# A change to a kernel

A Trainium2 kernel in Tile for eight cores. Each change is traced through the code before it is run; then its result is given, and at the end why.

## The inputs

From the reference program:

~~~python
kernel_name = 'mk_seq_postln_d1_jaxref_r4_ce2c85'
~~~

The reference program's inputs, by name, type and shape, before any split over the cores:

~~~text
L0_attn_x: bfloat16 [1, 4096, 256]
L0_attn_W_in: bfloat16 [1024, 256]
L0_attn_W_conv: bfloat16 [512, 1, 4]
L0_attn_b_conv: bfloat16 [512]
L0_attn_W_dt: bfloat16 [512, 512]
L0_attn_b_dt: bfloat16 [512]
L0_attn_W_B: bfloat16 [16, 512]
L0_attn_W_C: bfloat16 [16, 512]
L0_attn_A_log: bfloat16 [512, 16]
L0_attn_W_out: bfloat16 [256, 512]
L0_ffn_router_weight: bfloat16 [32, 256]
L0_ffn_e_score_bias: bfloat16 [32]
L0_ffn_gate_up_proj: bfloat16 [32, 256, 256]
L0_ffn_down_proj: bfloat16 [32, 256, 128]
L0_ffn_shared_gate_w: bfloat16 [256, 256]
L0_ffn_shared_up_w: bfloat16 [256, 256]
L0_ffn_shared_down_w: bfloat16 [256, 256]
~~~

## The kernel

This version passes the check below.

~~~python
from contextlib import nullcontext
import ml_dtypes
import numpy as np
from concourse import mybir
import concourse.bass as bass
F = mybir.dt.float32
B = mybir.dt.bfloat16
ALU = mybir.AluOpType
AF = mybir.ActivationFunctionType
GROUPS = [list(range(8))]
NJ = 4
ALL = ("core_a", "core_b", "hbm")
def input_shard_spec():
    return {"L0_ffn_gate_up_proj": (ALL, None, None), "L0_ffn_down_proj": (ALL, None, None)}
def _consts():
    k = np.arange(128)
    ident = np.eye(128, dtype=np.float32)
    ysel = np.zeros((128, 4, 32), np.float32)
    for g in range(4):
        ysel[:, g, :] = (8 * g + k[:, None] // 16) == np.arange(32)[None, :]
    sel = np.zeros((128, 8, 128), np.float32)
    for g in range(8):
        sel[:, g, :] = (k[:, None] % 64) == (8 * g + k[None, :] // 16)
    mask = np.ones((8, NJ), np.float32)
    mask[0, 0] = 0.0
    return ident, ysel.reshape(128, -1), sel.reshape(128, -1).astype(ml_dtypes.bfloat16), mask
def _weave(main, sides):
    live = [[g, at, rate, 0.0] for g, at, rate in sides]
    for i, _ in enumerate(main):
        for s in live:
            if i >= s[1] and s[0] is not None:
                s[3] += s[2]
                while s[3] >= 1.0 and s[0] is not None:
                    s[3] -= 1.0
                    if next(s[0], "end") == "end":
                        s[0] = None
    rest = [s[0] for s in live if s[0] is not None]
    while rest:
        rest = [g for g in rest if next(g, "end") != "end"]
class _InOrder:
    def __init__(self, tc, eng):
        self.tc, self.eng, self.on = tc, eng, False
    def __getattr__(self, name):
        fn = getattr(self.eng, name)
        def call(*a, **k):
            r = fn(*a, **k)
            if self.on:
                self.tc.keep_in_program_order(r)
            return r
        return call
def kernel(tc, ins, outs):
    nc = tc.nc
    V, G, S, P = (_InOrder(tc, e) for e in (nc.vector, nc.gpsimd, nc.scalar, nc.tensor))
    Y = nc.sync
    I = {k.replace("L0_", ""): v for k, v in ins.items()}
    x = I["attn_x"]
    out = outs[0]
    ident_c, ysel_c, sel_c, mask_c = _consts()
    ident_d = nc.inline_tensor(ident_c, name="c_ident")
    ysel_d = nc.inline_tensor(ysel_c, name="c_ysel")
    sel_d = nc.inline_tensor(sel_c, name="c_sel")
    mask_d = nc.inline_tensor(mask_c, name="c_mask")
    with (
        tc.sbuf_pool(name="w", bufs=1) as wp,
        tc.sbuf_pool(name="st", bufs=2) as st,
        tc.sbuf_pool(name="fr", bufs=1) as fr,
        tc.sbuf_pool(name="sc", bufs=3) as sc,
        tc.sbuf_pool(name="bk", bufs=1) as bk,
        tc.psum_pool(name="py", bufs=1) as py,
        tc.psum_pool(name="pd", bufs=2) as pd,
        tc.psum_pool(name="pm", bufs=4) as pm,
        tc.psum_pool(name="pa", bufs=1) as pa,
    ):
        wz = wp.tile([128, 128], B, name="wz")
        V.memset(wz[:], 0.0)
        wu = py.tile([128, 128], F, name="wu", tag="yp")
        for _ in range(40):
            P.matmul(wu[:], wz[:], wz[:], start=True, stop=True)
        identf = wp.tile([128, 128], F, name="identf")
        S.dma_start(out=identf[:], in_=ident_d[:])
        win_n = st.tile([128, 4, 256], B, name="win_n", tag="gn", bufs=2)
        wi = I["attn_W_in"][:, :].rearrange("(c p) h -> p c h", p=128)
        S.dma_start(out=win_n[:], in_=wi[:, 0:4])
        warm = wp.tile([128, 1], F, name="warm")
        S.activation(warm[:], wz[:, 0:1], AF.Tanh)
        pid = Y.partition_id()
        xn = wp.tile([128, NJ, 256], B, name="xn")
        x4 = x[0].rearrange("(j r p) h -> r p j h", j=NJ, r=8)
        xsrc = x4[bass.ds(pid, 1)].rearrange("a p j h -> (a p) j h")
        Y.dma_start(out=xn[:, 0:1], in_=xsrc[:, 0:1])
        xh = wp.tile([NJ, 3, 256], B, name="xh")
        xf = x[0]
        xm = xf.rearrange("(m i) h -> m i h", i=128)[:, 125:128, :]
        Y.dma_start(out=xh[1:NJ], in_=xm[bass.ds(pid + 7, 3, 8)])
        Y.dma_start(out=xh[0:1], in_=xf[bass.ds(((pid + 7) % 8) * 128 + 125, 3), :].unsqueeze(0))
        mk = wp.tile([NJ, 1], F, name="mk")
        Y.dma_start(out=mk[:], in_=mask_d[bass.ds(pid, 1), :].rearrange("a p -> p a"))
        Y.dma_start(out=xn[:, 1:NJ], in_=xsrc[:, 1:NJ])
        wconv = wp.tile([128, 4, 4], B, name="wconv")
        S.dma_start(out=wconv[:], in_=I["attn_W_conv"][:, 0, :].rearrange("(b p) k -> p b k", p=128))
        wdt_n = st.tile([128, 4, 512], B, name="wdt_n", tag="gn4", bufs=1)
        S.dma_start(out=wdt_n[:], in_=I["attn_W_dt"][:, :].rearrange("(c p) h -> p c h", p=128))
        brow = wp.tile([1, 2, 512], B, name="brow")
        Y.dma_start(out=brow[:, 0, :], in_=I["attn_b_conv"][:].unsqueeze(0))
        Y.dma_start(out=brow[:, 1, :], in_=I["attn_b_dt"][:].unsqueeze(0))
        wbc_n = st.tile([32, 512], B, name="wbc_n", bufs=1)
        Y.dma_start(out=wbc_n[0:16, :], in_=I["attn_W_B"][:, :])
        Y.dma_start(out=wbc_n[16:32, :], in_=I["attn_W_C"][:, :])
        alog = wp.tile([8, 128], B, name="alog")
        al = I["attn_A_log"][:, :].flatten().rearrange("(b s a q) -> s b a q", b=4, s=8, a=2)
        for a_ in range(2):
            Y.dma_start(out=alog[4 * a_:4 * a_ + 4, :], in_=al[bass.ds(pid, 1), :, a_, :].rearrange("s b q -> (s b) q"))
        sel = wp.tile([128, 8, 128], B, name="sel")
        Y.dma_start(out=sel[:], in_=sel_d[:, :].rearrange("p (g m) -> p g m", g=8))
        winz_n = st.tile([128, 4, 256], B, name="winz_n", tag="gn", bufs=2)
        Y.dma_start(out=winz_n[:], in_=wi[:, 4:8])
        ident = wp.tile([128, 128], B, name="ident")
        V.tensor_copy(ident[:], identf[:])
        ev = [0]
        def evac(dst, src):
            ev[0] += 1
            if ev[0] % 2:
                V.tensor_copy(dst, src)
            else:
                S.copy(dst, src)
        def tbank():
            return pm.tile([128, 8, 128], B, name="tb", tag="mm")
        winT = wp.tile([128, 2, 2, 512], B, name="winT")
        def prep_win(half, src):
            t = tbank()
            for k in range(2):
                for c in range(4):
                    P.transpose(t[:, 4 * k + c, :], src[:, c, 128 * k:128 * k + 128], ident[:])
            t = t[:].rearrange("p (k c) m -> p k c m", k=2)
            o = winT[:, half].rearrange("p k (c m) -> p k c m", c=4)
            S.copy(o[:, :, 0:2], t[:, :, 0:2])
            (S.copy if half else V.tensor_copy)(o[:, :, 2:4], t[:, :, 2:4])
        xT = wp.tile([128, 2, NJ, 131], B, name="xT")
        def prep_x(j0, j1):
            t = tbank()
            for j in range(j0, j1):
                for k in range(2):
                    P.transpose(t[:, 4 * k + j, :], xn[:, j, 128 * k:128 * k + 128], ident[:])
            V.tensor_copy(xT[:, :, j0:j1, 3:131], t[:].rearrange("p (k j) m -> p k j m", k=2)[:, :, j0:j1])
        prep_x(0, 1)
        prep_win(0, win_n)
        def widen(parts):
            t = pm.tile([128, 4, 128], F, name="tw", tag="mm")
            for slot, part in enumerate(parts):
                n = part.shape[0]
                P.matmul(t[:, slot, :], part, ident[0:n, :], start=True, stop=True)
            return t
        V.tensor_scalar(xh[:], xh[:], mk[:], None, ALU.mult)
        for k in range(2):
            t = widen([xh[:, i, 128 * k:128 * k + 128] for i in range(3)])
            evac(xT[:, k, :, 0:3], t[:, 0:3, 0:NJ].rearrange("p i j -> p j i"))
        wcf = wp.tile([128, 4, 4], F, name="wcf")
        V.tensor_copy(wcf[:], wconv[:])
        dg = wp.tile([128, 4, 4, 128], B, name="dg")
        for b in range(4):
            for k in range(4):
                (V if k < 2 else G).tensor_scalar(dg[:, b, k, :], ident[:], wcf[:, b, k:k + 1], None, ALU.mult)
        wdtT = wp.tile([128, 4, 512], B, name="wdtT")
        wbcT = wp.tile([128, 4, 2, 8, 16], B, name="wbcT")
        def prep_front():
            for cc in range(2):
                t = tbank()
                for c2 in range(2):
                    for o in range(4):
                        ci = 2 * cc + c2
                        P.transpose(t[:, 4 * c2 + o, :], wdt_n[:, o, 128 * ci:128 * ci + 128], ident[:])
                evac(wdtT[:, 2 * cc:2 * cc + 2, :].rearrange("p c (o m) -> p (c o) m", o=4), t[:])
            t = widen([wbc_n[:, 128 * c:128 * c + 128] for c in range(4)])
            for i in range(2):
                (V.tensor_copy if i else S.copy)(wbcT[:, :, i], t[:, 0:4, 16 * i:16 * i + 16].unsqueeze(2).to_broadcast([128, 4, 8, 16]))
        V.tensor_scalar(brow[:, 1, :], brow[:, 1, :], 2.0, None, ALU.mult)
        ones1 = wp.tile([1, 128], B, name="ones1")
        V.memset(ones1[:], 1.0)
        mhalf = wp.tile([128, 1], F, name="mhalf")
        V.memset(mhalf[:], -0.5)
        aneg = wp.tile([128, 8], F, name="aneg")
        def prep_late():
            t = widen([alog[:]])
            S.activation(aneg[:], t[:, 0, 0:8], AF.Exp)
            V.tensor_scalar(aneg[:], aneg[:], -1.0, None, ALU.mult)
        last = {"hC": None, "exp": None, "silu": None}
        def after(ins):
            return tc.issue_after(ins) if ins is not None else nullcontext()
        recvs, bcs = [], []
        def front(j):
            xi2 = fr.tile([128, 2, 4, 131], B, name="xi2", tag="xi2")
            xi_hi, xi_lo = xi2[:, 0], xi2[:, 1]
            for b2 in range(2):
                ps = pm.tile([128, 2, 256], F, name="xi_ps", tag="mm")
                for b in range(2):
                    bb = 2 * b2 + b
                    for k in range(2):
                        P.matmul(ps[:, b, 0:131], winT[:, 0, k, 128 * bb:128 * bb + 128], xT[:, k, j, :],
                                 start=(k == 0), stop=(k == 1))
                S.copy(xi_hi[:, 2 * b2:2 * b2 + 2, :], ps[:, :, 0:131])
                V.tensor_tensor(xi_lo[:, 2 * b2:2 * b2 + 2, :], ps[:, :, 0:131], xi_hi[:, 2 * b2:2 * b2 + 2, :], ALU.subtract)
            yield
            if j == 0:
                prep_x(1, NJ)
                prep_front()
            ca = pm.tile([128, 4, 128], F, name="ca", tag="mm")
            for b in range(4):
                P.matmul(ca[:, b, :], brow[:, 0, 128 * b:128 * b + 128], ones1[:], start=True, stop=False)
                for q, xi in enumerate((xi_hi, xi_lo)):
                    for k in range(4):
                        P.matmul(ca[:, b, :], dg[:, b, k, :], xi[:, b, k:k + 128], start=False, stop=(q == 1 and k == 3))
            if j == 0:
                for _ in range(30):
                    P.matmul(wu[:], wz[:], wz[:], start=True, stop=True)
            th = fr.tile([128, 4, 128], F, name="th", tag="xi2")
            with after(last["exp"] if j == 1 else None):
                S.activation(th[:], ca[:], AF.Tanh, scale=0.5)
            yield
            u2 = fr.tile([128, 4, 128], F, name="u2")
            V.scalar_tensor_tensor(u2[:], th[:], 1.0, ca[:], ALU.add, ALU.mult)
            uh = fr.tile([128, 4, 128], B, name="uh")
            ul = fr.tile([128, 4, 128], B, name="ul")
            V.tensor_copy(uh[:], u2[:])
            (G if j else V).tensor_tensor(ul[:], u2[:], uh[:], ALU.subtract)
            yield
            dtp = pm.tile([128, 4, 128], F, name="dtp", tag="mm")
            for b in range(4):
                P.matmul(dtp[:, b, :], brow[:, 1, 128 * b:128 * b + 128], ones1[:], start=True, stop=False)
                for q, uu in enumerate((uh, ul)):
                    for c in range(4):
                        P.matmul(dtp[:, b, :], wdtT[:, c, 128 * b:128 * b + 128], uu[:, c, :], start=False, stop=(q == 1 and c == 3))
            pay = fr.tile([128, 2, 4, 128], F, name="pay")
            pays = fr.tile([128, 2, 4, 128], B, name="pays")
            S.activation(pay[:, 0], dtp[:], AF.Softplus, scale=0.5)
            S.copy(pays[:, 0], pay[:, 0])
            bcp = pm.tile([128, 2, 128], F, name="bcp", tag="mm")
            for i in range(2):
                for q, uu in enumerate((uh, ul)):
                    for c in range(4):
                        P.matmul(bcp[:, i, :], wbcT[:, c, i].rearrange("p d n -> p (d n)"), uu[:, c, :], start=(q == 0 and c == 0), stop=(q == 1 and c == 3))
            bcm = fr.tile([128, 2, 128], F, name="bcm")
            S.copy(bcm[:], bcp[:])
            yield
            V.scalar_tensor_tensor(pay[:, 1], u2[:], 0.125, pay[:, 0], ALU.mult, ALU.mult)
            (G if j else V).tensor_tensor(pays[:, 1], pay[:, 0], pays[:, 0], ALU.subtract)
            yield
            made[j] = (pay, pays, bcm)
            if j == 0:
                prep_late()
            yield
        made = {}
        recvw = fr.tile([128, 8, 128], F, name="recvw")
        def send(j):
            pay, pays, bcm = made.pop(j)
            rdt = fr.tile([128, 8, 128], B, name="rdt", bufs=2)
            rw = recvw[64 * (j % 2):64 * (j % 2) + 64]
            bce = fr.tile([128, 8, 256], F, name="bce", bufs=2)
            with tc.collective(replica_groups=GROUPS, shared_outs=[rdt[:], rw, bce[:]], sems=3, stream="f") as cc:
                s0, s1, s2 = cc.sems
                rr = "R (S p) b f -> S (b p) R f"
                n2 = cc.remote_dma_broadcast_einops(rw, pay[:, 1], remote_sem=s2, rearrange=rr)
                n0 = 0
                for q in range(2):
                    n0 += cc.remote_dma_broadcast_einops(rdt[64 * q:64 * q + 64], pays[:, q], remote_sem=s0, rearrange=rr)
                n1 = cc.remote_dma_broadcast_einops(bce[:], bcm[:].rearrange("p i f -> p (i f)"), remote_sem=s1, repeat="R p f -> S p R f")
                cc.wait_inc(s2, n2, acquire=[rw])
                cc.wait_inc(s0, n0, acquire=[rdt[:]])
                cc.wait_inc(s1, n1, acquire=[bce[:]])
            recv = (rdt, rw)
            recvs.append(recv)
            bcs.append(bce)
            yield
        hl = [wp.tile([128, 8], F, name=f"hl{i}") for i in range(2)]
        yrs = []
        UNITS = [(j, (0, 1)) for j in range(NJ)]
        PIECES = [(u, g, hf) for u, (j, hfs) in enumerate(UNITS) for g in (0, 4, 1, 5, 2, 6, 3, 7) for hf in hfs]
        def load(i):
            u, g, hf = PIECES[i]
            rdt, rw = recvs[UNITS[u][0]]
            rr = slice(4 * hf, 4 * hf + 4)
            dB = sc.tile([128, 512], F, name="dB", bufs=7)
            src = rw[8 * g:8 * g + 8, rr, :].rearrange("p r f -> p (r f)")
            Y.dma_start(out=dB[:], in_=src.unsqueeze(1).to_broadcast([8, 16, 512]))
            ps = pd.tile([128, 512], F, name="sp")
            P.matmul(ps[:], sel[:, g, :], rdt[:, rr, :].rearrange("p r f -> p (r f)"), start=True, stop=True)
            dA = sc.tile([128, 512], F, name="dA", bufs=7)
            ac = 4 * (g % 2) + g // 2
            last["exp"] = S.activation(dA[:], ps[:], AF.Exp, scale=aneg[:, ac:ac + 1]).ins
            return dA, dB
        def on_pool(i):
            return i >= 16 and i % 4 == 3
        def mul(i, dB):
            u, g, hf = PIECES[i]
            d1 = dB[:].rearrange("p (r f) -> p r f", r=4)
            bc = bcs[UNITS[u][0]][:].rearrange("p r (k f) -> p r k f", k=2)
            (G if on_pool(i) else V).tensor_tensor(d1, d1, bc[:, 4 * hf:4 * hf + 4, 0, :], ALU.mult)
        ysel = wp.tile([128, 4, 32], F, name="ysel")
        Y.dma_start(out=ysel[:], in_=ysel_d[:, :].rearrange("p (a m) -> p a m", m=32))
        def scan():
            n = len(PIECES)
            ahead = [load(i) for i in range(5)]
            for i in range(4):
                if i < 2 or on_pool(i):
                    mul(i, ahead[i][1])
            hcs, due, batches = [], [], []
            for i, (u, g, hf) in enumerate(PIECES):
                j, hfs = UNITS[u]
                nt = 64 * len(hfs)
                rr = slice(4 * hf, 4 * hf + 4)
                if i + 5 < n:
                    ahead.append(load(i + 5))
                if i + 4 < n and on_pool(i + 4):
                    mul(i + 4, ahead[i + 4][1])
                if i + 2 < n and not on_pool(i + 2):
                    mul(i + 2, ahead[i + 2][1])
                dA, dB = ahead[i]
                if g == 0 and hf == hfs[0]:
                    yp = py.tile([128, 512], F, name="yp", tag="yp")
                    ysb = sc.tile([64, 8, nt], F, name="ysb", tag="ysb", bufs=1)
                if hf == hfs[0]:
                    init = hl[(u + 1) % 2][:, g:g + 1] if u else 0.0
                h = sc.tile([128, 512], F, name="h", bufs=3)
                V.tensor_tensor_scan(h[:], dA[:], dB[:], init, ALU.mult, ALU.add)
                init = h[:, 511:512]
                bc = bcs[j][:].rearrange("p r (k f) -> p r k f", k=2)
                hC = sc.tile([128, 512], F, name="hC", bufs=6)
                last["hC"] = G.tensor_tensor(hC[:].rearrange("p (r f) -> p r f", r=4), h[:].rearrange("p (r f) -> p r f", r=4), bc[:, rr, 1, :], ALU.mult).ins
                if hf == hfs[-1] and u < len(UNITS) - 1:
                    G.tensor_copy(hl[u % 2][:, g:g + 1], h[:, 511:512])
                hcs.append((g, hf, hC))
                if i % 4 == 3:
                    batches.append((i + (1 if i < n - 1 else 0), yp, hcs))
                    hcs = []
                if batches and i == batches[0][0]:
                    reduce(*batches.pop(0)[1:])
                if due and i == due[0][0]:
                    due.pop(0)[1]()
                if g == 7 and hf == hfs[-1]:
                    ends = unit_end(u, yp, ysb)
                    due += [(i + 1, ends[0]), (i + 2, ends[1])]
                yield
            for _, fn in due:
                fn()
        def reduce(yp, hcs):
            for g_, hf_, hC_ in hcs:
                r0 = 64 * hf_ + 32 * (g_ // 4)
                P.matmul(yp[r0:r0 + 32, :], ysel[:, g_ % 4, :], hC_[:], start=(g_ % 4 == 0), stop=(g_ % 4 == 3))
        def unit_end(u, yp, ysb):
            def copy():
                S.copy(ysb[:, 0:4, :], yp[0:64, :].rearrange("p (r f) -> p r f", r=4))
                S.copy(ysb[:, 4:8, :], yp[64:128, :].rearrange("p (r f) -> p r f", r=4))
            def send():
                yr = bk.tile([128, 4, 128], F, name="yr", tag="yr", bufs=1)
                with tc.collective(replica_groups=GROUPS, shared_outs=[yr[:]], sems=1, stream="y") as cc:
                    (s0,) = cc.sems
                    n0 = cc.remote_dma_broadcast_einops(yr[:], ysb[:], remote_sem=s0, rearrange="R (b p) S f -> S (R p) b f", sizes={"p": 16})
                    cc.wait_inc(s0, n0, acquire=[yr[:]])
                yrs.append(yr)
            return copy, send
        wall = [wp.tile([128, 8, 768], B, name=f"wall{e}") for e in range(4)]
        wsh = wp.tile([128, 2, 768], B, name="wsh")
        woutT = wp.tile([128, 4, 256], B, name="woutT")
        rT = wp.tile([128, 2, 128], B, name="rT")
        ebias = wp.tile([128, 32], F, name="ebias")
        def prep_moe():
            gn = st.tile([128, 4, 2, 256], B, name="gn", tag="gn4", bufs=1)
            Y.dma_start(out=gn[:], in_=I["ffn_gate_up_proj"][:, :, :].rearrange("e (c p) h -> p e c h", p=128))
            dn = st.tile([128, 4, 2, 128], B, name="dn", tag="gn", bufs=2)
            Y.dma_start(out=dn[:], in_=I["ffn_down_proj"][:, :, :].rearrange("e (c p) i -> p e c i", p=128))
            prep_win(1, winz_n)
            wout_n = st.tile([128, 2, 512], B, name="wout_n", tag="gn", bufs=2)
            Y.dma_start(out=wout_n[:], in_=I["attn_W_out"][:, :].rearrange("(c p) h -> p c h", p=128))
            rt_n = st.tile([32, 256], B, name="rt_n", bufs=1)
            Y.dma_start(out=rt_n[:], in_=I["ffn_router_weight"][:, :])
            ebias_b = st.tile([128, 32], B, name="ebias_b", bufs=1)
            Y.dma_start(out=ebias_b[:], in_=I["ffn_e_score_bias"][:].partition_broadcast(128))
            sd_n = st.tile([128, 2, 256], B, name="sd_n", tag="wbc_n", bufs=1)
            Y.dma_start(out=sd_n[:], in_=I["ffn_shared_down_w"][:, :].rearrange("(c p) h -> p c h", p=128))
            own = st.tile([128, 4, 768], B, name="own", bufs=1)
            yield
            def own_copy(e):
                t = tbank()
                for c in range(2):
                    for k in range(2):
                        P.transpose(t[:, 2 * c + k, :], gn[:, e, c, 128 * k:128 * k + 128], ident[:])
                    P.transpose(t[:, 4 + c, :], dn[:, e, c, :], ident[:])
                S.copy(own[:, e, :], t[:, 0:6, :].rearrange("p q m -> p (q m)"))
            def own_send(e):
                with after(last["hC"]), tc.collective(replica_groups=GROUPS, shared_outs=[wall[e][:]], sems=1, stream=f"w{e}") as cc:
                    (s0,) = cc.sems
                    n0 = cc.remote_dma_broadcast_einops(wall[e][:], own[:, e, :], remote_sem=s0, repeat="R p f -> S p R f")
                    cc.wait_inc(s0, n0, acquire=[wall[e][:]])
            own_copy(0)
            own_send(0)
            yield
            own_copy(1)
            yield
            own_copy(2)
            yield
            own_copy(3)
            own_send(1)
            yield
            sg_n = st.tile([128, 2, 2, 256], B, name="sg_n", tag="gn4", bufs=1)
            Y.dma_start(out=sg_n[:, 0], in_=I["ffn_shared_gate_w"][:, :].rearrange("(c p) h -> p c h", p=128))
            Y.dma_start(out=sg_n[:, 1], in_=I["ffn_shared_up_w"][:, :].rearrange("(c p) h -> p c h", p=128))
            t = tbank()
            for b in range(4):
                for c in range(2):
                    P.transpose(t[:, 2 * b + c, :], wout_n[:, c, 128 * b:128 * b + 128], ident[:])
            S.copy(woutT[:].rearrange("p b (c m) -> p (b c) m", c=2), t[:])
            t = widen([rt_n[:, 128 * k:128 * k + 128] for k in range(2)])
            S.copy(rT[:], t[:, 0:2, :])
            V.tensor_copy(ebias[:], ebias_b[:])
            for _ in range(5):
                yield
            own_send(2)
            yield
            t = tbank()
            for i in range(2):
                for c in range(2):
                    for k in range(2):
                        P.transpose(t[:, 4 * i + 2 * c + k, :], sg_n[:, c, i, 128 * k:128 * k + 128], ident[:])
            S.copy(wsh[:, :, 0:512], t[:].rearrange("p (e q) m -> p e (q m)", e=2))
            t = tbank()
            for i in range(2):
                for c in range(2):
                    P.transpose(t[:, 2 * i + c, :], sd_n[:, c, 128 * i:128 * i + 128], ident[:])
            S.copy(wsh[:, :, 512:768], t[:, 0:4, :].rearrange("p (e q) m -> p e (q m)", e=2))
            yield
            yield
            own_send(3)
            yield
        def ln_stats(r, nt):
            stt = bk.tile([nt, 6], F, name="bst", tag="bst")
            V.bn_stats(stt[:], r[:])
            mv = bk.tile([nt, 2], F, name="bmv", tag="bmv")
            V.bn_aggr(mv[:], stt[:])
            ve = bk.tile([nt, 1], F, name="ve", tag="ve")
            V.tensor_scalar(ve[:], mv[:, 1:2], 1e-5, None, ALU.add)
            rs = bk.tile([nt, 1], F, name="rs", tag="rs")
            G.tensor_tensor(rs[:], ve[:], mhalf[0:nt], ALU.pow)
            return mv, rs
        def ln_apply(r, st_, o):
            mv, rs = st_
            V.tensor_scalar(o[:], r[:], mv[:, 0:1], rs[:], ALU.subtract, ALU.mult)
        def back_z(u):
            j, hfs = UNITS[u]
            nt = 64 * len(hfs)
            xTu = xT[:, :, j, 3:131]
            zp = pm.tile([128, 4, nt], F, name="zp", tag="mm")
            for b in range(4):
                for k in range(2):
                    P.matmul(zp[:, b, :], winT[:, 1, k, 128 * b:128 * b + 128], xTu[:, k], start=(k == 0), stop=(k == 1))
            tz = bk.tile([128, 4, nt], F, name="tz", tag="tz", bufs=1)
            S.activation(tz[:], zp[:], AF.Tanh, scale=0.5)
            yield
            sz = st.tile([128, 4, nt], F, name="sz", tag="gn", bufs=2)
            V.scalar_tensor_tensor(sz[:], tz[:], 1.0, zp[:], ALU.add, ALU.mult)
            szs[u] = sz
            yield
        szs = {}
        def back(u):
            j, hfs = UNITS[u]
            nt = 64 * len(hfs)
            xnu = xn[:, j, :]
            final = u == len(UNITS) - 1
            yr, sz = yrs[u], szs[u]
            g2 = bk.tile([128, 4, nt], F, name="g2", tag="tz", bufs=1)
            V.tensor_tensor(g2[:], yr[:], sz[:], ALU.mult)
            gh = bk.tile([128, 4, nt], B, name="gh", tag="gh")
            gl = bk.tile([128, 4, nt], B, name="gl", tag="gl")
            S.copy(gh[:], g2[:])
            yield
            V.tensor_tensor(gl[:], g2[:], gh[:], ALU.subtract)
            op = pm.tile([nt, 256], F, name="op", tag="mm")
            n = 0
            for gg in (gh, gl):
                for b in range(4):
                    P.matmul(op[:], gg[:, b, :], woutT[:, b, :], start=(n == 0), stop=(n == 7))
                    n += 1
            yield
            r = bk.tile([nt, 256], F, name="r", tag="r", bufs=2)
            V.scalar_tensor_tensor(r[:], op[:], 0.5, xnu, ALU.mult, ALU.add)
            ln1 = ln_stats(r, nt)
            yield
            yield
            x1 = bk.tile([nt, 256], F, name="x1", tag="x1", bufs=2)
            ln_apply(r, ln1, x1)
            xtp = pm.tile([128, 2, nt], F, name="xtp", tag="mm")
            for k in range(2):
                P.transpose(xtp[:, k, :], x1[:, 128 * k:128 * k + 128], identf[0:nt, 0:nt])
            xth = bk.tile([128, 2, nt], B, name="xth", tag="xth", bufs=2)
            xtl = bk.tile([128, 2, nt], B, name="xtl", tag="xtl", bufs=2)
            yield
            S.copy(xth[:], xtp[:])
            yield
            V.tensor_tensor(xtl[:], xtp[:], xth[:], ALU.subtract)
            lgw = pm.tile([nt, 128], F, name="lg", tag="mm")
            lg = lgw[:, 0:32]
            n = 0
            for xx in (xth, xtl):
                for k in range(2):
                    P.matmul(lgw[:], xx[:, k, :], rT[:, k, :], start=(n == 0), stop=(n == 3))
                    n += 1
            yield
            ORDER = (0, 1, 2, 3, 4, 5, 6, 7, 8)
            live = {}
            def stage_a(i):
                q = ORDER[i]
                ne = 4 if q < 8 else 2
                W = wall[q // 2][:, 4 * (q % 2):4 * (q % 2) + 4] if q < 8 else wsh
                gp = pm.tile([128, 4, nt], F, name="gp", tag="mm")
                up = pm.tile([128, 4, nt], F, name="up", tag="mm")
                for c, pt in enumerate((gp, up)):
                    for e in range(ne):
                        for k in range(2):
                            o_ = 256 * c + 128 * k
                            P.matmul(pt[:, e, :], W[:, e, o_:o_ + 128], xth[:, k, :], start=(k == 0), stop=(k == 1))
                if final and i >= 3:
                    tu = sc.tile([128, 2, 4, nt], B, name="tul", tag="hC", bufs=6)
                else:
                    tu = bk.tile([128, 3, 4, nt], B, name="tu", bufs=3)
                S.activation(tu[:, 0, 0:ne], gp[:, 0:ne], AF.Silu if final else AF.Copy)
                if not final:
                    S.activation(tu[:, 2, 0:ne], gp[:, 0:ne], AF.Tanh, scale=0.5)
                    S.activation(tu[:, 1, 0:ne], up[:, 0:ne], AF.Copy, scale=0.5)
                elif final and i > 3 and i % 2:
                    V.tensor_copy(tu[:, 1, 0:ne], up[:, 0:ne])
                else:
                    S.copy(tu[:, 1, 0:ne], up[:, 0:ne])
                live[i] = (q, ne, W, tu)
            def stage_w(i):
                q, ne, W, tu = live[i]
                if q < 8:
                    (G if i % 4 else V).tensor_tensor(tu[:, 1], tu[:, 1], wbc[:, q], ALU.mult)
            def stage_m(i):
                q, ne, W, tu = live[i]
                V.tensor_tensor(tu[:, 0, 0:ne], tu[:, 0, 0:ne], tu[:, 1, 0:ne], ALU.mult)
                if not final:
                    V.tensor_tensor(tu[:, 2, 0:ne], tu[:, 2, 0:ne], tu[:, 0, 0:ne], ALU.mult)
            def stage_c(i):
                q, ne, W, tu = live.pop(i)
                halves = (0,) if final else (0, 2)
                for v in halves:
                    for e in range(ne):
                        P.matmul(acc[:], tu[:, v, e, :], W[:, e, 512:768], start=(i == 0 and v == 0 and e == 0),
                                 stop=(i == 8 and v == halves[-1] and e == ne - 1))
            def small(name, w=1):
                return bk.tile([nt, w], F, name=name, tag=name, bufs=2)
            mx = small("mx")
            V.reduce_max(mx[:], lg, axis=mybir.AxisListType.X)
            nmx = small("nmx")
            V.tensor_scalar(nmx[:], mx[:], -1.0, None, ALU.mult)
            pe_ = small("pe_", 32)
            sm = small("sm")
            S.activation(pe_[:], lg, AF.Exp, bias=nmx[:], accum_out=sm[:])
            stage_a(0)
            yield
            rc = small("rc")
            V.reciprocal(rc[:], sm[:])
            co = small("co", 32)
            V.scalar_tensor_tensor(co[:], pe_[:], rc[:], ebias[0:nt, :], ALU.mult, ALU.add)
            t8 = small("t8", 8)
            V.max(t8[:], co[:])
            ws = small("ws", 32)
            wsum = small("wsum")
            V.scalar_tensor_tensor(ws[:], co[:], t8[:, 5:6], pe_[:], ALU.is_ge, ALU.mult, accum_out=wsum[:])
            V.tensor_scalar(wsum[:], wsum[:], rc[:], 1e-12, ALU.mult, ALU.max)
            rw = small("rw")
            V.reciprocal(rw[:], wsum[:])
            wb = bk.tile([nt, 32], B, name="wb", tag="wb")
            V.tensor_scalar(wb[:], ws[:], rw[:], rc[:], ALU.mult, ALU.mult)
            stage_a(1)
            if final:
                stage_a(2)
                stage_a(3)
            yield
            wtp = pm.tile([32, nt], B, name="wtp", tag="mm")
            P.transpose(wtp[:], wb[:], ident[0:nt, 0:nt])
            wt = bk.tile([32, nt], B, name="wt", tag="wt")
            S.copy(wt[:], wtp[:])
            wbc = st.tile([128, 8, 4, 128], B, name="wbc", tag="own", bufs=1)
            def spread(q):
                wps = pm.tile([128, 4, nt], F, name="wps", tag="mm")
                for r_ in range(4):
                    ex = 4 * (4 * (q % 2) + r_) + q // 2
                    P.matmul(wps[:, r_, :], ident[0:32, ex:ex + 1].to_broadcast([32, 128]), wt[:], start=True, stop=True)
                return wps
            if not final:
                stage_a(2)
            yield
            acc = pa.tile([nt, 256], F, name="acc", tag="acc")
            if final:
                for i in range(4, 9):
                    stage_a(i)
                    yield
                for i in range(9):
                    stage_m(i)
                    q, ne, W, tu = live[i]
                    if q < 8:
                        wps = spread(q)
                        V.tensor_tensor(tu[:, 0], tu[:, 0], wps[:], ALU.mult)
                    stage_c(i)
                    yield
            else:
                for q in range(8):
                    S.copy(wbc[:, q], spread(q)[:])
                    if q in (2, 4):
                        stage_w(q // 2 - 1)
                    if q % 2:
                        yield
                for i in range(9):
                    stage_m(i)
                    stage_c(i)
                    if i + 3 < 9:
                        stage_a(i + 3)
                    if i + 2 < 9:
                        stage_w(i + 2)
                    yield
            r2 = bk.tile([nt, 256], F, name="r2", tag="r", bufs=2)
            V.tensor_tensor(r2[:], acc[:], x1[:], ALU.add)
            ln2 = ln_stats(r2, nt)
            yield
            yield
            o = bk.tile([nt, 256], B, name="o", tag="o")
            ln_apply(r2, ln2, o)
            yield
            og = st.tile([nt, 8, 256], B, name="og", tag="gn4", bufs=1)
            with tc.collective(replica_groups=GROUPS, shared_outs=[og[:]], sems=1, stream="o") as cc:
                (s0,) = cc.sems
                n0 = cc.remote_dma_broadcast_einops(og[:], o[:], remote_sem=s0, repeat="R p f -> S p R f")
                cc.wait_inc(s0, n0, acquire=[og[:]])
            t0 = 1024 * j + 512 * hfs[0]
            Y.dma_start(out=out[0, t0:t0 + 8 * nt, :].rearrange("(r p) h -> p r h", r=8), in_=og[:])
            yield
        for _ in front(0):
            pass
        for _ in send(0):
            pass
        sides = [(front(1), 0, 1.0), (send(1), 7, 1.0), (prep_moe(), 0, 1.0)]
        sides += [(front(2), 9, 1.0), (send(2), 16, 1.0), (front(3), 17, 1.0), (send(3), 32, 1.0)]
        sides += [(back_z(u), 16 * u + 10, 0.5) for u in range(NJ)]
        sides += [(back(u), 16 * (u + 1) + 3, 1.5) for u in range(NJ - 1)]
        sides.append((back(NJ - 1), 64, 1.0))
        _weave(scan(), sides)
~~~

## The check

Each version is built for the chip and then run in the instruction-level simulator with its race detector on. The run must end, and the outputs must be finite and agree with the reference within bounds. A version can fail by a data race, a semaphore race, a deadlock, NaN or inf, wrong values, a read of memory that it has not written, or a refusal by the build. The simulator fills memory that was never written with NaN and refuses most reads of bytes that still belong to an earlier tile. Tile gives a tile its slot at its first write; tiles of one tag take their slots in the order in which the code first writes them, while other ready work may be reordered; a deadlock over slots is found when the kernel is built.

## Change 1, to the kernel above

~~~diff
--- before.py
+++ after.py
@@ -642,4 +642,5 @@
         sides += [(back_z(u), 16 * u + 10, 0.5) for u in range(NJ)]
         sides += [(back(u), 16 * (u + 1) + 3, 1.5) for u in range(NJ - 1)]
         sides.append((back(NJ - 1), 64, 1.0))
+        V.on = True
         _weave(scan(), sides)
~~~

### Trace

1. The diff has one hunk. `V.on = True` is added after the last `sides.append` and before `_weave(scan(), sides)`. No tile, shape, tag, semaphore or index changes. It touches only the branch `if self.on: self.tc.keep_in_program_order(r)`, so every Vector instruction created while `_weave` runs is pinned to the order in which the code creates it. G, S and P keep `on` False. `front(0)` and `send(0)` were traced before the switch.

2. Is the assignment itself sound? `on` is set in `__init__`, so it is an ordinary instance attribute and `__getattr__` does not intercept it. `fn(*a, **k)` returns `r` as before. The body of `keep_in_program_order` is not printed; its name states the order it fixes.

3. What can a fixed order break? A Vector instruction X may need a slot whose old tile has its last reader on Vector, created after X. Free scheduling could run that reader first; pinned order cannot. The single-buffer tags used by more than one generator need checking: `tz`, `gn4`, `own`, and in `ln_stats` `bst`, `bmv`, `ve`, `rs` (pool `bk`, `bufs=1`).

4. Trip counts: 4 units × 8 groups × 2 halves give 64 pieces, so i runs 0..63. Counting the yields of a non-final `back`: y1 g2/gh, y2 op, y3 r and `ln_stats`, y4 empty, y5 `ln_apply` into x1, y6 xth, y7 lg, y8, y9, y10, four in the q loop (y11-y14), nine in the stage loop (y15-y23), y24 r2 and the second `ln_stats`, y25 empty, y26 `ln_apply` into o, y27 og.

5. First overlap: back(0) starts at i=19 and back(1) at i=35, both at rate 1.5. After i=35 back(0) has made 25 steps; at i=36 it makes 26 and 27, and back(1), later in `sides`, makes 2 and 3. The second `ln_apply` of back(0) (step 26) is therefore created before the `ln_stats` of back(1) (step 3). The pair back(1)/back(2) is the same picture shifted by 16. Tag `bmv` is read out before it is reused there.

6. Tag `tz`: tz of unit 1 is written at i=27, while g2 of unit 0 is read by gl at i=20. `own` is last sent at about i=13, before the first `wbc`. The `gn` tile sz1 comes at i=29, after sz0 was read at i=19. These close by the counts.

7. Last overlap: back(2) starts at i=51, so 13 trips × 1.5 = 19.5, giving 19 steps by i=63. back(3) has start 64, which i never reaches, so it begins in `rest = [g for g in rest if next(g, "end") != "end"]`, one step per generator per round, back(2) ahead of back(3). In round n back(2) does step 19+n and back(3) does step n.

8. Round 3: back(3) runs `V.bn_aggr(mv[:], stt[:])`, taking the only `bmv` slot. Round 5: back(2) runs step 24, the second `ln_stats`, whose `bn_aggr` first writes a new `bmv` tile. Only after that, in the same round, back(3) runs step 5: `V.tensor_scalar(o[:], r[:], mv[:, 0:1], rs[:], ...)`, the last reader of its own mv.

9. Could the new mv take the slot earlier? No: tiles of a tag are first written in code order, and back(3)'s came in round 3. So back(2)'s `bn_aggr` waits for back(3)'s mv to be released, the release waits for back(3)'s `ln_apply`, and the pinned order puts that `ln_apply` behind back(2)'s `bn_aggr`. This is a cycle. Before the change the scheduler could run the `ln_apply` first, as its inputs r, mv and rs do not depend on back(2)'s second statistics.

10. Does another slot open the cycle? `bufs=1` belongs to pool `bk` and `bmv` gives no override. Tag `rs` repeats the pattern: G's `pow` for back(2) needs the slot that the same `ln_apply` reads. Tag `r` has 2 buffers: r of back(3) and r2 of back(2) fit, since r of back(2) was read at its step 5.

11. Weighing: no operand or bytes change, so no numeric or space fault is introduced. The `bmv` cycle follows from fixed trip counts and not from timing, so it is certain once Vector order is pinned, and slot deadlocks are found at the build. The forecast is a deadlock.

Verdict before the run: it deadlocks (chance of passing: 5 in 100).

### Result

The version deadlocked.

~~~text
concourse.bass_interp.DeadlockException: Deadlock detected!
Tile bmv_3120 (needed by I-3121, InstBNStatsAggregate from kernel.py::46) is waiting for a slot of tag 'bmv' (without tag= or offset=, a tile's tag is its name) of pool 'bk' (bufs=1); all of that tag's slots are held by bmv_3104.
If the tiles on a line above must be live at the same time, raise bufs= for their tag or give some of them another tag.
Core 0, ins I-3123, InstTensorScalarPtr from kernel.py::46 deadlocked waiting for instruction I-3121, InstBNStatsAggregate from kernel.py::46 to complete in instruction I-3123
Core 0, ins I-3125, InstTensorTensor from kernel.py::46 deadlocked waiting for instruction I-3123, InstTensorScalarPtr from kernel.py::46 to complete in instruction I-3125
Core 0, ins I-3135, InstTensorScalarPtr from kernels/tile_own_9d675
~~~

## Trying a fix

Steps 8 and 9 found it. `bmv_3104` is back(3)'s first `mv`; `bmv_3120`, needed by I-3121, is back(2)'s second. I-3123 is back(2)'s `ve` write and I-3125 its `pow`, both merely queued behind I-3121. `bmv` needs a second slot.

~~~diff
--- before.py
+++ after.py
@@ -434,5 +434,5 @@
             stt = bk.tile([nt, 6], F, name="bst", tag="bst")
             V.bn_stats(stt[:], r[:])
-            mv = bk.tile([nt, 2], F, name="bmv", tag="bmv")
+            mv = bk.tile([nt, 2], F, name="bmv", tag="bmv", bufs=2)
             V.bn_aggr(mv[:], stt[:])
             ve = bk.tile([nt, 1], F, name="ve", tag="ve")
~~~

With two slots I-3121 writes beside back(3)'s live `mv`, and the pinned `ln_apply` follows. `rs` may stay single: its `pow` is on G, unpinned, and no Vector instruction ahead of back(3)'s `ln_apply` needs it. The slot adds 8 bytes per partition, 32 when padded; a recount of the pools leaves about 600 bytes of about 208 KiB. Tag `mm` holds at most four live tiles in code order. The remaining risk is a miscount there or in space. Chance of passing: 88 in 100.

The patched version passed the check.

The run confirms that a second `bmv` slot suffices in the simulator; the patched version was not run on a chip. It cures the fault: Vector stays pinned, at 32 padded bytes per partition. The start and rate of `back` in `sides` are another place, untested. The run does not check the forecast's "about 600 bytes". "both merely queued behind I-3121" is false: the `ve` add reads the `mv` that I-3121 writes, and the `pow` reads `ve`.

## Why change 1 failed

The rule comes from the code and the check's note on slots together: where a tag has one slot, first writes follow code order and Vector order is pinned, the last Vector reader of a tile must be created before the Vector write that opens the tag's next tile. Before the change Vector was free to run the ready `ln_apply` first, and that freedom protected these lines.

On a chip. The build stops while the instructions are being ordered, so no program exists and nothing reaches a chip.

The trace in hindsight. The forecast was right, with the right cause. Steps 7 to 9 decided it, and the patched version passed with only the `bmv` slot added.

Step 10 is false in "Tag `rs` repeats the pattern". The `pow` goes through `G`, whose `on` stays False, and no Vector instruction between it and `back(3)`'s `ln_apply` needs its result. With `bmv` free, the `ln_apply` can run and release `rs`. The patched version left `rs` at one slot and passed, so `rs` alone closes no cycle.

Step 3 names `gn4`, which step 6 never closes, and its list leaves out `gh`, `gl`, `wb`, `wt`, `o`, `yr` and `acc`, which are single-buffer tags that successive `back` units also use. None of them deadlocked in the patched version. Step 2 reads `keep_in_program_order` from its name, since its body is not printed; the result supports that reading.

To carry over. When a change pins one engine to program order, list the single-buffer tags shared by interleaved generators and check, through the tail loop too, that each tile's last reader on that engine is created before the first instruction of that engine that makes, or waits for, the tag's next first write.
